# A change to a kernel

A Trainium2 kernel in raw Bass. Each change is traced through the code before it is run; then its result is given, and at the end why.

## The inputs

From the reference program:

~~~python
kernel_name = 'mk_gnn_preln_d2_gnn_r32_1899d2'
~~~

The reference program's inputs, by name, type and shape:

~~~text
x: float32 [3125, 64]
src: int32 [103125]
dst: int32 [103125]
edge_weight: float32 [103125]
L0_gnn_W0: float32 [64, 64]
L0_gnn_b0: float32 [64]
L0_gnn_W1: float32 [64, 64]
L0_gnn_b1: float32 [64]
L1_gnn_W1: float32 [128, 128]
L1_gnn_b1: float32 [128]
L1_gnn_W2: float32 [128, 64]
L1_gnn_b2: float32 [64]
~~~

## The kernel

This version passes the check below. Parts that the changes do not touch are left out, as marked.

~~~python
# ... lines 1 to 3 stand in the diff
N = 3125
F = 64
HID = 128
E = 103125
PN = 125
NB = N // PN
TE = 128
GT = 16
GE = GT * TE
NG = -(-E // GE)
PAIRS = (NG - 1) // 2
AHEAD = 2
TILES = (NG + AHEAD) * GT
LAST = -(-(E - (NG - 1) * GE) // TE)
NS = 128
FIELDS = 5
CB = 7
EB = 26
DB = EB // 2
ROUNDS = 12
assert NG == 4 * (ROUNDS + 1) - 1
CHUNKS = [range(b, min(b + CB, NB)) for b in range(0, NB, CB)]
W = 72
HW = W // 2
HR = 3 * HW
NV = -(-N // W)
NW = N + W
SECOND = 6
PRIMED = 2
# ... lines 33 to 39 stand in the diff
def gnn_kernel(nc, x, src_t, dst_t, w_t, dst_row, w0T, b0, w1T, b1, W1, eb1, W2, eb2, out):
    f32, bf16, i32 = mybir.dt.float32, mybir.dt.bfloat16, mybir.dt.int32
    ALU = mybir.AluOpType
    ACT = mybir.ActivationFunctionType
    X = mybir.AxisListType.X
    ctx = ExitStack()
    with ctx:
        def sb(name, shape, dt=f32):
            return ctx.enter_context(nc.sbuf_tensor(name, shape, dt))
        def sem(name):
            return ctx.enter_context(nc.semaphore(name))
        xt_d = nc.dram_tensor("xt_table", (N, F), f32, kind="Internal").ap()
        p_d = nc.dram_tensor("p_table", (N, HID), f32, kind="Internal").ap()
        qf_d = nc.dram_tensor("q_full", (N, HID), f32, kind="Internal").ap()
        off_d = nc.dram_tensor("offset_rows", (NG, GE), bf16, kind="Internal").ap()
        slot_d = nc.dram_tensor("slot_rows", (NG + AHEAD, 2 * EB * NS), bf16, kind="Internal").ap()
        a_d = nc.dram_tensor("adjacency", (NG, 128, NB * W), f32, kind="Internal").ap()
        q_d = nc.dram_tensor("q_table", (NW, 3 * HID), bf16, kind="Internal").ap()
        dstT = sb("dstT", [128, TILES])
        wT = sb("wT", [128, TILES])
        offT = sb("offT", [128, TILES])
        x_sb = sb("x_sb", [PN, NB, F])
        A = sb("A", [PN, NB, F])
        Bw = sb("Bw", [128, NB * F])
        Cw = sb("Cw", [128, NB * F])
        HTw = sb("HTw", [128, NB * 128])
        B = Bw[0:PN, :].rearrange("p (b f) -> p b f", b=NB)
        C = Cw[0:PN, :].rearrange("p (b f) -> p b f", b=NB)
        HT = HTw[0:F + 1, 0:NB * PN].rearrange("f (b p) -> f b p", b=NB)
        aggTw = sb("aggTw", [128, NW])
        RT = sb("RT", [HID, NW])
        degree = RT[0:1, :]
        w0_sb = sb("w0_sb", [F, F])
        w1_sb = sb("w1_sb", [F, F])
        W1a = sb("W1a", [F, HID])
        W1b = sb("W1b", [F + 1, HID])
        W1ab = sb("W1ab", [F + 1, HID])
        W2_sb = sb("W2_sb", [HID, F])
        yb = sb("yb", [128, 2, F])
        ZQ = sb("ZQ", [W, 3 * HID], bf16)
        ysq = sb("ysq", [128, 2, F])
        b2b = sb("b2b", [128, F])
# ... lines 82 to 85 left out
        before = sb("before", [128, 128], bf16)
# ... lines 87 to 101 left out
        rows = sb("rows", [128, 12, NB])
        arg = sb("arg", [128, NB])
        ans = sb("ans", [128, NB])
# ... lines 105 to 134 left out
        PQ = carve(NB * HID)[0:PN].rearrange("p (b h) -> p b h", h=HID)
        P3 = carve(NB * 3 * HID // 2, bf16, PN).rearrange("p (b c h) -> p b c h", c=3, h=HID)
# ... lines 137 to 145 left out
        OTs = [carve(NB * NS // 2, bf16, PN).rearrange("p (b s) -> p b s", s=NS) for _ in range(2)]
        Os = [carve(NB * W).rearrange("p (b w) -> p b w", w=W) for _ in range(2)]
        end = at[0]
        OTd = [[v.bitcast(bf16).rearrange("p (b s) -> p b s", s=NS) for v in pair] for pair in (
            (HTw[0:HR, 0:NB * NS // 2], HTw[0:HR, NB * NS // 2:NB * NS]),
            (A[0:HR, :, :].rearrange("p b f -> p (b f)"), aggTw[0:HR, GE // 2:GE // 2 + NB * NS // 2]))]
        src_bc, dst_bc = Bw[0:PN, :].bitcast(bf16), Cw[0:HR, :].bitcast(bf16)
        Hs = arena[:, 0:NB * HID].rearrange("p (b h) -> p b h", h=HID)
        at[0] = early
        Q3 = carve(NB * 3 * HID // 2, bf16, PN).rearrange("p (b c h) -> p b c h", c=3, h=HID)
        assert at[0] <= early + 2 * GT * (HID + W)
        at[0] = early + 2 * GT * (HID + W)
        RQ = carve(NB * HID, parts=PN).rearrange("p (b h) -> p b h", h=HID)
        at[0] = end - 2 * NB * W - NB * NS
        QF = carve(NB * HID, parts=PN).rearrange("p (b h) -> p b h", h=HID)
# ... lines 161 to 168 left out
        PS = ctx.enter_context(nc.psum_tensor("PS", [128, 4096], f32))
        MU = PS[0:PN, 0:NB * F].rearrange("p (b f) -> p b f", b=NB)
# ... lines 171 to 185 left out
        sums_ps = [PS[0:PN, o:o + NB * F].rearrange("p (b f) -> p b f", b=NB) for o in (2048, 2048 - F)]
        edges_in, x_in, weights_in = sem("edges_in"), sem("x_in"), sem("weights_in")
        consts_set = sem("consts_set")
        vec = sem("vec")
        asked, answered = sem("asked"), sem("answered")
        base_ps, table_set = sem("base_ps"), sem("table_set")
        ranks_set, ranks_ps, ranks_checked = sem("ranks_set"), sem("ranks_ps"), sem("ranks_checked")
        norm_in, ht_ps, ht_set, mu_ps = sem("norm_in"), sem("ht_ps"), sem("ht_set"), sem("mu_ps")
# ... lines 194 to 197 left out
        square_asked, square_set = sem("square_asked"), sem("square_set")
        xt_set, xt_stored = sem("xt_set"), sem("xt_stored")
# ... lines 200 to 288 left out
        def _(sp):
# ... lines 290 to 292 left out
            sp.dma_start(yb[:, 0, :], b0.partition_broadcast(128)).then_inc(weights_in, 16)
            sp.dma_start(yb[:, 1, :], b1.partition_broadcast(128)).then_inc(weights_in, 16)
# ... lines 295 to 329 left out
            def store_table(l):
                sp.wait_ge(xt_set, l + 1)
                sp.dma_start(xt_d.rearrange("(p b) f -> p b f", b=NB), A[:, :, :]).then_inc(xt_stored, 16)
# ... lines 333 to 354 left out
            def load_q(dest, base, done):
                for part in range(3):
                    sp.dma_start(dest[HW * part:HW * part + HW, :, :],
                                 q_d[bass.ds(base, W), HID * part:HID * part + HID]
                                 .rearrange("(a n) h -> n a h", a=2)).then_inc(done, 16)
# ... lines 360 to 370 left out
            def load_slots(j, c):
# ... lines 372 to 375 left out
                sp.dma_start(src_bc, row[0:NB * NS].partition_broadcast(PN)).then_inc(slots_in, 16)
# ... lines 377 to 398 left out
            sp.dma_start(out.rearrange("(p b) f -> p b f", b=NB), A[:, :, :]).then_inc(out_stored, 16)
# ... lines 400 to 403 left out
        def _(pool):
# ... lines 405 to 417 left out
            pool.affine_select(out=before[:, :], in_=before[:, :], compare_op=ALU.is_ge, fill=0.0,
# ... lines 419 to 422 left out
            pool.memset(aggTw[:, :], 0.0).then_inc(agg_cleared, 1)
            def any_gather(i, table, dest):
                with pool.Fori(0, NG) as g:
                    pool.wait_ge(any_idx[i], 16 * (g + 1))
                    pool.wait_ge(any_rows[i], nth(g - 1))
                    pool.sem_inc(begun, 1)
                    for t in range(GT):
                        pool.indirect_dma_start(dest[:, t, :], None, table[:, :],
                                                bass.IndirectOffsetOnAxis(ap=idx[0][:, t:t + 1], axis=0))\
                            .then_inc(any_gathered[i], 16)
                    if i == 2:
                        pool.wait_ge(any_qidx[i], nth(g))
                        pool.sem_inc(begun, 1)
                        for t in range(GT):
                            pool.indirect_dma_start(GP[1][:, t, :], None, qf_d[:, :],
                                                    bass.IndirectOffsetOnAxis(ap=idx[1][:, t:t + 1], axis=0))\
                                .then_inc(any_gathered_q[i], 16)
            def gather(j, c, first):
                i, k = step_of(j, c), c
                tiles = LAST if is_last(j, c) else GT
                pool.wait_ge(idx_in[k], 8 * (i - k) + 16)
                pool.wait_ge(relu_set, nth(2 * (i - 2) + 1))
                pool.sem_inc(begun, 1)
                for t in range(tiles):
                    pool.indirect_dma_start(GP[k][:, t, :], None, p_d[:, :],
                                            bass.IndirectOffsetOnAxis(ap=idx[k][:, t:t + 1], axis=0))\
                        .then_inc(gathered[k], 16)
            fast = in_order(pool, 1)
            for l in range(2):
                if l == 1:
                    with pool.If(fast == 1):
                        pool.wait_ge(folded_ps, 1)
                        pool.wait_ge(rows_ps, 1)
                        pool.memset(degree, 0.0).then_inc(agg_cleared, 1)
                        pool.memset(aggTw[:, :], 0.0).then_inc(agg_cleared, 1)
                with pool.If(fast == 0):
                    pool.wait_ge(xt_stored, 16 * (l + 1))
                    any_gather(l, xt_d, G)
            pool.wait_ge(p_stored, 16)
            with pool.If(fast == 0):
                pool.wait_ge(qf_stored, 16)
# ... lines 464 to 481 stand in the diff
                nc.scalar.activation(dst, source, ACT.Square).then_inc(square_set, 1)
            def copy_ht():
                sc.wait_ge(ht_ps, 1)
                for c in range(0, NB, 4):
                    n = min(4, NB - c)
                    ps = PS[0:F, 128 * c:128 * c + 500][:, 0:PN * n].rearrange("f (b p) -> f b p", b=n)
                    last = nc.scalar.activation(HT[0:F, c:c + n, :], ps, ACT.Copy)
                return last
            def take_slots(g, k):
                sc.wait_ge(slots_done, nth(g))
                sc.wait_ge(onehots_set, nth(g - 2))
                nc.scalar.activation(slot_dst[:, bass.ds(g, 1), :], slots_ps[:, 1:2, 0:NB], ACT.Copy)
                nc.scalar.activation(slots[k][:, :, :, :].rearrange("p f b d -> p (f b) d"),
                                     slots_ps.rearrange("p f b -> p (f b)").unsqueeze(2)
                                     .broadcast_to([128, FIELDS * EB, 2]), ACT.Copy).then_inc(slots_set, 1)
            def take_rows(g, k):
                sc.wait_ge(row_done, nth(g))
                sc.wait_ge(row_saved, nth(g - 2))
                nc.scalar.activation(slot_row[k][:, :], row_t_ps, ACT.Copy).then_inc(row_set, 1)
            def evict(g, k, n):
                take_slots(g + 1, 1 - k)
                take_rows(g + 1, 1 - k)
                sc.wait_ge(saved, nth(g - 2))
                sc.wait_ge(applied, nth(g - 2))
                for c, bs in enumerate(CHUNKS):
# ... lines 507 to 524 stand in the diff
                        take_slots(0, 0)
                        take_rows(0, 0)
                        groups(sc, evict)
                    fast = in_order(sc, 1)
                if l == 0:
                    sc.wait_ge(folded_ps, 1)
                    for c in range(0, N, 500):
                        n = min(500, N - c)
                        last = nc.scalar.activation(HT[0:F, :, c // NB:(c + n) // NB],
                                                    fold_ps[c // 500][:, 0:n].rearrange("f (p b) -> f b p", b=NB),
# ... lines 535 to 544 stand in the diff
                ps = PS[0:F, 128 * c:128 * c + 500][:, 0:PN * n].rearrange("f (b p) -> f b p", b=n)
                last = nc.scalar.activation(HT[0:F, c:c + n, :], ps, ACT.Copy)
            last.then_inc(ht_set, 1)
            sc.wait_ge(p_ps, 1)
            nc.scalar.activation(PQ, PS[0:PN, 0:NB * HID].rearrange("p (b h) -> p b h", b=NB),
                                 ACT.Copy).then_inc(p_set, 1)
            sc.wait_ge(p_set, 1)
            nc.scalar.activation(P3[:, :, 0, :], PQ, ACT.Copy).then_inc(parts_set, 1)
            sc.wait_ge(q_ps, 1)
            nc.scalar.activation(QF, PS[0:PN, 0:NB * HID].rearrange("p (b h) -> p b h", b=NB),
                                 ACT.Copy).then_inc(q_set, 1)
            sc.wait_ge(q_set, 1)
            nc.scalar.activation(Q3[:, :, 0, :], QF, ACT.Copy).then_inc(parts_set, 1)
            for i, (whole, parts) in enumerate(((PQ, P3), (RQ, Q3))):
                sc.wait_ge(rest_set, i + 1)
                nc.scalar.activation(parts[:, :, 1, :], whole, ACT.Copy).then_inc(parts_set, 1)
            sc.wait_ge(rest_set, 3)
            nc.scalar.activation(P3[:, :, 2, :], PQ, ACT.Copy).then_inc(p3_set, 1)
            sc.wait_ge(rest_set, 4)
            nc.scalar.activation(Q3[:, :, 2, :], RQ, ACT.Copy).then_inc(q3_set, 1)
            sc.wait_ge(self_ps, 1)
            for c in range(0, NB, 4):
                n = min(4, NB - c)
                ps = PS[:, 128 * c:128 * c + 500][:, 0:PN * n].rearrange("f (b p) -> f b p", b=n)
                last = nc.scalar.activation(RT[:, 0:N].rearrange("f (p b) -> f b p", b=NB)[:, c:c + n, :],
                                            ps, ACT.Relu)
            last.then_inc(self_set, 1)
            def relu_gathered(j, c):
                i, k = step_of(j, c), c
                sc.wait_ge(sum_done, nth(i - 2))
                for half in range(2):
                    sc.wait_ge(t_added, nth(2 * i + half))
                    part = slice(8 * half, 8 * half + 8)
                    nc.scalar.activation(H[k][:, part, :], GP[k][:, part, :], ACT.Relu).then_inc(relu_set, 1)
            def relu_slots(j, c):
                m = step_of(j, c)
                sc.wait_ge(s_sum_done, nth(m - 1))
                for q, bs in enumerate(QUADS):
                    sc.wait_ge(s_t_done, nth(len(QUADS) * m + q))
                    nc.scalar.activation(Hs[:, bs[0]:bs[-1] + 1, :], ts_ps[q % 2][:, 0:len(bs), :], ACT.Relu)\
                        .then_inc(s_relu_set, 1)
            def relu_step(j, c, first):
                if not first:
                    relu_gathered(*back(j, c))
                if not is_last(j, c):
                    relu_slots(j, c)
            with sc.If(fast == 1):
                sc.wait_ge(q_stored, 16)
                sc.wait_ge(p3_set, 1)
                rounds(sc, relu_step)
                relu_gathered(ROUNDS, 1)
# ... lines 596 to 611 stand in the diff
            def squares_ready():
                ve.wait_ge(square_set, n_square[0])
            P_ = slice(0, PN)
            def row(i):
                return rows[P_, i, :]
            a_, s_ = arg[P_, :], ans[P_, :]
            SS, S, NX, ATN, T, Q_, Z, T1, T2, T3, AC, BC = range(12)
            def tt(o, i, j, op):
# ... lines 620 to 660 stand in the diff
                link(ve.tensor_reduce(row(T1), source, X, ALU.add))
                ts(row(T1), row(T1), 1.0 / F, ALU.mult)
                tt(dst, source, wide(row(T1)), ALU.subtract)
                tt(C[:, :, :], dst, dst, ALU.mult)
                link(ve.tensor_reduce(row(T2), C[:, :, :], X, ALU.add))
                ask(ve.tensor_scalar(a_, row(T2), 1.0 / F, 1e-5, ALU.mult, ALU.add))
                link(ve.reciprocal(row(T1), s_))
                link(ve.scalar_tensor_tensor(dst, dst, 0.0, wide(row(T1)), ALU.max, ALU.mult))
# ... lines 669 to 715 stand in the diff
            ve.wait_ge(consts_set, 13)
            link(ve.tensor_copy(dstT[:, :], dstI))
            ve.tensor_copy(ramp[:, :], rampi[:, :])
            link(ve.tensor_copy(rampb[:, :], rampi[:, :]))
            ve.tensor_copy(ramp1b[:, :], ramp[:, 1:1 + W])
            ve.tensor_tensor(ident2[:, :], ident[:, 0:F], ident[:, F:2 * F], ALU.add)
            ve.tensor_copy(slot_of, rampb[:, 0:NS].unsqueeze(2).broadcast_to([128, NS, GT]))
            ve.tensor_copy(colp[:, :], colpi[:, :])
            link(ve.tensor_copy(vtab[:, :], vtabi[:, :]))
            for a in range(2):
                ts(halfp[:, 2 + a:3 + a], colp[:, :], float((a + 1) * HW), ALU.is_ge, -float(HW), ALU.mult)
            tt(halfp[:, 2:3], halfp[:, 2:3], halfp[:, 3:4], ALU.add)
            tt(halfp[:, 0:1], halfp[:, 2:3], colp[:, :], ALU.add)
            ts(halfp[:, 1:2], halfp[:, 0:1], float(HW), ALU.add)
            ts(halfp[:, 2:4], halfp[:, 0:2], 1.0, ALU.add)
            def twice(table):
                return table.unsqueeze(2).broadcast_to([128, TILES, 2])
            link(ve.tensor_copy(u[0], srcI))
            ts(ui, u[0], 1.0 / NB, ALU.mult)
            link(ve.tensor_copy(u[1], ui))
            link(ve.scalar_tensor_tensor(u[0], u[1], -float(NB), u[0], ALU.mult, ALU.add))
            ts(u[2], u[0], 0.0, ALU.is_lt)
            ts(u[3], u[0], float(NB), ALU.is_ge)
            tt(u[3], u[3], u[2], ALU.subtract)
            tt(u[1], u[1], u[3], ALU.add)
            link(ve.scalar_tensor_tensor(u[0], u[3], -float(NB), u[0], ALU.mult, ALU.add))
            ts(u[2], dstT[:, :], 0.0, ALU.is_ge)
            link(ve.scalar_tensor_tensor(u[0], u[0], 1.0, u[2], ALU.add, ALU.mult))
            ts(bktT, twice(u[0]), -1.0, ALU.add)
            ve.wait_ge(off_in, 16)
            ts(flag[0:NG, 5:6], row_i[:, 0:1], 0.0, ALU.max)
            ve.tensor_scalar(row_b, row_i, flag[0:NG, 5:6], None, ALU.subtract).then_inc(off_set, 1)
            ve.wait_ge(off_set, 1)
            ve.wait_ge(base_ps, 1)
            link(ve.tensor_scalar(basef[:, :], PS[:, 3584:3584 + NG + AHEAD], 0.0, None, ALU.max))
            tt(offT[:, :].rearrange("p (g t) -> p g t", t=GT), dstT[:, :].rearrange("p (g t) -> p g t", t=GT),
               basef[:, :].unsqueeze(2).broadcast_to([128, NG + AHEAD, GT]), ALU.subtract)
            ve.tensor_copy(fieldT[:, :, 0, :], twice(u[1]))
            ts(fieldT[:, :, 1, :], twice(offT[:, :]), 1.0, ALU.add)
            link(ve.tensor_copy(fieldT[:, :, 2, :], twice(wT[:, :])))
            tt(u[0], wT[:, :], fieldT[:, :, 2, 0], ALU.subtract)
            link(ve.tensor_copy(fieldT[:, :, 3, :], twice(u[0])))
            tt(fieldT[:, :, 4, :], twice(u[0]), fieldT[:, :, 3, :], ALU.subtract)
            ts(u[2], offT[:, :], float(W), ALU.is_lt)
            link(ve.scalar_tensor_tensor(u[3], offT[:, :], 0.0, u[2], ALU.is_ge, ALU.mult))
            ve.tensor_reduce(flag[:, 0:1], u[3], X, ALU.add).then_inc(norm_in, 1)
            ve.wait_ge(base_ps, 2)
            link(ve.tensor_scalar(flag[:, 1:2], PS[:, 3072:3073], float(E), None, ALU.is_equal))
            link(ve.tensor_copy(oki[0:1, 0:1], flag[0:1, 1:2]))
            link(ve.memset(rankT, 0.0))
            ve.wait_ge(off_stored, 16)
            ve.tensor_copy(tabi[0:1, :], basef[0:1, :]).then_inc(table_set, 1)
            ve.wait_ge(x_in, 16)
            layer_norm(A[:, :, :], x_sb[:, :, :])
            ve.wait_ge(vec, n_vec[0])
# ... lines 771 to 789 stand in the diff
            def bucket_edges(g, k):
                ve.wait_ge(prefix_done, nth(g - 2))
                ve.wait_ge(field_set, nth(g - 2))
                ve.wait_ge(picked, nth(g - 2))
                nc.vector.tensor_tensor(BK[k].rearrange("p t (b d) -> p t b d", d=2), pairs(rampb[:, 0:EB], GT),
                                        bktT[:, bass.ds(g * GT, GT), :].unsqueeze(2).broadcast_to([128, GT, DB, 2]),
                                        ALU.is_equal).then_inc(bucket_set, 1)
            def edge_fields(g, k):
                ve.wait_ge(bucket_set, nth(g))
                ve.wait_ge(slots_done, nth(g - 2))
                shape = [128, GT, FIELDS, DB, 2]
                nc.vector.tensor_tensor(GF[k].rearrange("p t f (b d) -> p t f b d", d=2),
                                        BK[k].rearrange("p t (b d) -> p t b d", d=2).unsqueeze(2).broadcast_to(shape),
                                        fieldT[:, bass.ds(g * GT, GT), :, :].unsqueeze(3).broadcast_to(shape),
                                        ALU.mult).then_inc(field_set, 1)
            def pick(g, k):
                ve.wait_ge(prefix_done, nth(g))
                ve.wait_ge(bucket_set, nth(g))
                ve.wait_ge(rank_set, nth(g - 1))
                nc.vector.tensor_tensor(BP, BK[k], prefix_ps, ALU.mult).then_inc(picked, 1)
            def rank_edges(g):
                ve.wait_ge(picked, nth(g))
                with nc.allow_low_precision(reason="one term of each sum is not zero, and a rank below 256 is exact"):
                    nc.vector.tensor_reduce(rankT[:, bass.ds(g * GT, GT)], BP, X, ALU.add).then_inc(rank_set, 1)
            def rank_onehots(g, k):
                ve.wait_ge(slots_done, nth(g - 2))
                ve.wait_ge(rank_set, nth(g))
                nc.vector.tensor_tensor(S1[k], slot_of,
                                        rankT[:, bass.ds(g * GT, GT)].unsqueeze(1).broadcast_to([128, NS, GT]),
                                        ALU.is_equal).then_inc(slot1_set, 1)
            def slot_destinations(g, k):
                ve.wait_ge(slots_set, nth(g))
                nc.vector.tensor_tensor(OD.rearrange("p b (w d) -> p b w d", d=2), pairs(ramp1b[:, :], NB),
                                        slots[k][:, 1, 0:NB, :].unsqueeze(2).broadcast_to([128, NB, HW, 2]),
                                        ALU.is_equal).then_inc(dst1_set, 1)
            def slot_sources(g, k):
                ve.wait_ge(blocks_done[-1], nth(g - 2))
                nc.vector.tensor_tensor(OS[k].rearrange("p b (n d) -> p b n d", d=2), pairs(rampb[:, :], NB),
                                        slots[k][:, 0, 0:NB, :].unsqueeze(2).broadcast_to([128, NB, 64, 2]),
                                        ALU.is_equal)
            def slot_weights(g, k):
                ve.wait_ge(dst1_set, nth(g))
                for c in range(3):
                    last = nc.vector.tensor_tensor(
                        WD[k][:, c].rearrange("p b (w d) -> p b w d", d=2), OD.rearrange("p b (w d) -> p b w d", d=2),
                        slots[k][:, 2 + c, 0:NB, :].unsqueeze(2).broadcast_to([128, NB, HW, 2]), ALU.mult)
# ... lines 836 to 871 left out
            def second_layer():
                def body(g, _, n, k):
                    ve.wait_ge(cone_set, nth(g - 2))
                    nc.vector.tensor_copy(offb[k], offT[:, bass.ds(g * GT, GT)].unsqueeze(2)
                                          .broadcast_to([128, GT, 2])).then_inc(cdloc_set, 1)
# ... lines 877 to 879 left out
                    nc.vector.tensor_tensor(OC[k].rearrange("p t (w d) -> p t w d", d=2),
                                            rampb[:, 0:W].rearrange("p (w d) -> p w d", d=2).unsqueeze(1)
                                            .broadcast_to(shape),
                                            offb[k].unsqueeze(2).broadcast_to(shape),
# ... lines 884 to 894 left out
            def any_order(i):
# ... lines 896 to 906 left out
                with ve.Fori(0, NG) as g:
# ... lines 908 to 910 left out
                        nc.vector.tensor_scalar(idx[1][:, :], dstT[:, cols], 0.0, None, ALU.max)\
                            .then_inc(any_qidx[i], 1)
                        ve.wait_ge(any_gathered_q[i], 16 * GT * (g + 1))
                    ve.wait_ge(any_gathered[i], 16 * GT * (g + 1))
                    ve.wait_ge(any_sum[i], NV * g + PRIMED)
                    if i == 2:
                        nc.vector.tensor_tensor(GP[0], GP[0], GP[1], ALU.add).then_inc(any_dloc[i], 1)
                        ve.wait_ge(any_dloc[i], (NV + 1) * g + 1 + PRIMED)
                        nc.vector.tensor_scalar(H[0], GP[0], 0.0, None, ALU.max).then_inc(any_rows[i], 1)
                    else:
                        nc.vector.tensor_tensor(M[:, :, 0:F], G, wT[:, cols].unsqueeze(2)
                                                .broadcast_to([128, GT, F]), ALU.mult).then_inc(any_rows[i], 1)
                    with ve.Fori(0, NV) as v:
                        n = g * NV + v
                        ve.wait_ge(any_onehot[i], nth(n - 1))
                        nc.vector.tensor_scalar(dloc[0][:, :], dstT[:, cols], vtab[:, bass.ds(v, 1)], None,
                                                ALU.subtract).then_inc(any_dloc[i], 1)
                        ve.wait_ge(any_dloc[i], nth(n + (g + 1 if i == 2 else 0)))
                        ve.wait_ge(any_sum[i], nth(n - 1))
                        for t in range(GT):
                            last = nc.vector.tensor_scalar(O[0][:, t, :], ramp[:, 0:W], dloc[0][:, t:t + 1],
                                                           None, ALU.is_equal)
                        last.then_inc(any_onehot[i], 1)
                        ve.wait_ge(any_sum[i], nth(n))
                        ve.wait_ge(any_added[i], nth(n - 1))
                        if i < 2:
                            win = degree[:, bass.ds(v * W, W)]
                            nc.vector.tensor_tensor(win, win, any_ps[F:F + 1, :], ALU.add)
                        win = dest[:, bass.ds(v * W, W)]
                        nc.vector.tensor_tensor(win, win, source, ALU.add).then_inc(any_added[i], 1)
                ve.wait_ge(any_added[i], nth(NG * NV - 1))
            def check_ranks():
                link(ve.tensor_reduce(flag[:, 2:3], rankT, X, ALU.max))
                ve.tensor_scalar(flag[:, 3:4], flag[:, 2:3], float(NS - 1), None, ALU.is_le).then_inc(ranks_set, 1)
                ve.wait_ge(ranks_ps, 1)
                link(ve.tensor_scalar(flag[:, 4:5], PS[:, 3072:3073], 128.0, None, ALU.is_equal))
                link(ve.tensor_scalar(flag[:, 4:5], flag[:, 4:5], flag[:, 1:2], None, ALU.mult))
                ve.tensor_copy(oki[0:1, 1:2], flag[0:1, 4:5]).then_inc(ranks_checked, 1)
            def act_scales(l):
                ve.sem_inc(sums_set, 1)
                ve.wait_ge(rows_ps, l + 1)
# ... lines 952 to 971 stand in the diff
                    fast = in_order(ve, 0)
                    with ve.If(fast == 1):
                        ve.wait_ge(xt_set, 1)
                        ve.wait_ge(agg_cleared, 1)
                        first_layer()
                    check_ranks()
                    fast = in_order(ve, 1)
                else:
                    with ve.If(fast == 1):
                        ve.wait_ge(xt_set, 2)
                        ve.wait_ge(agg_cleared, 3)
                        second_layer()
                with ve.If(fast == 0):
                    any_order(l)
                act_scales(l)
            link(ve.scalar_tensor_tensor(A[:, :, :], sums_ps[1], 0.0, wide(row(S)), ALU.max, ALU.mult))
            tt(x_sb[:, :, :], x_sb[:, :, :], A[:, :, :], ALU.add)
            layer_norm(A[:, :, :], x_sb[:, :, :])
            ve.sem_inc(norm_in, 1)
            ve.wait_ge(counts_ps, 1)
            link(ve.tensor_copy(row(Z), PS[0:PN, 3584:3584 + NB]))
            ts(row(Z), row(Z), 1.0, ALU.add, 1.0, ALU.max)
            link(ve.reciprocal(row(Z), row(Z)))
            tt(x_sb[:, :, :], x_sb[:, :, :], b2b[P_, :].unsqueeze(1).broadcast_to([PN, NB, F]), ALU.add)
            link(ve.memset(RT[:, N:NW], 0.0))
            ve.wait_ge(p_stored, 16)
            for c in range(2):
                ve.wait_ge(parts_set, 2 * c + 1)
                ve.tensor_tensor(PQ, PQ, P3[:, :, c, :], ALU.subtract).then_inc(rest_set, 1)
                ve.wait_ge(parts_set, 2 * c + 2)
                ve.tensor_tensor(RQ, RQ if c else QF, Q3[:, :, c, :], ALU.subtract).then_inc(rest_set, 1)
            ve.wait_ge(self_set, 1)
            def destinations(j, c):
                i, k, g = step_of(j, c), c, f_group(j, c)
                ve.wait_ge(onehot_set, nth(i - 2))
                nc.vector.tensor_copy(dloc[k][:, :], offT[:, bass.ds(g * GT, GT)]).then_inc(dloc_set, 1)
                ve.wait_ge(dloc_set, nth(i))
                ve.wait_ge(sum_done, nth(i - 2))
                nc.vector.tensor_tensor(O[k], ramp[:, 0:W].unsqueeze(1).broadcast_to([128, GT, W]),
                                        dloc[k][:, :].unsqueeze(2).broadcast_to([128, GT, W]),
                                        ALU.is_equal).then_inc(onehot_set, 1)
# ... lines 1013 to 1017 left out
            def slot_rows(j, c):
# ... lines 1019 to 1021 left out
                nc.vector.tensor_scalar(OTs[k].rearrange("p b s -> p (b s)"), src_bc, colp[0:PN, :], None,
# ... lines 1023 to 1026 left out
                nc.vector.tensor_tensor(Os[k], ramp[:, 1:1 + W].unsqueeze(1).broadcast_to([128, NB, W]),
                                        slot_dst[:, bass.ds(g, 1), :].rearrange("p g b -> p (g b)")
                                        .unsqueeze(2).broadcast_to([128, NB, W]),
# ... lines 1030 to 1069 left out
            tt(A[:, :, :], MU, wide(row(Z)), ALU.mult)
            ve.tensor_tensor(A[:, :, :], A[:, :, :], x_sb[:, :, :], ALU.add).then_inc(fin_set, 1)
        @block.tensor
        def _(pe):
            mm = nc.tensor.matmul
            pe.wait_ge(primed, 1)
            def transposes():
                for b in range(NB):
                    last = nc.tensor.transpose(PS[0:F, 512 * (b // 4) + PN * (b % 4):
                                                  512 * (b // 4) + PN * (b % 4) + PN],
                                               A[:, b, :], ident[0:PN, 0:PN])
# ... lines 1081 to 1127 left out
            def apply(done, sums, adjacency):
                for b in range(NB):
                    half = slice(F * (b % 2), F * (b % 2) + F)
                    last = mm(sums[half, :], A[:, b, :], adjacency[0:PN, b, :], start=(b < 2), stop=(b >= NB - 2))
                last.then_inc(done, 1)
# ... lines 1133 to 1165 left out
            for l in range(2):
                if l == 0:
                    fast = in_order(pe, 0)
                    with pe.If(fast == 1):
# ... lines 1170 to 1173 left out
                        pe.wait_ge(xt_set, 1)
# ... lines 1175 to 1180 left out
                else:
                    with pe.If(fast == 1):
                        pe.wait_ge(xt_set, 2)
# ... lines 1184 to 1194 left out
                for b in range(NB):
                    last = mm(sums_ps[l][:, b, :], blocks[:, b, :], ident2[:, :], start=True, stop=True)
# ... lines 1197 to 1199 left out
            for b in range(NB):
                last = mm(PS[0:PN, 3584 + b:3585 + b], degree[:, 0:N].rearrange("f (p b) -> f b p", b=NB)[:, b, :],
# ... lines 1202 to 1206 left out
            for b in range(NB):
                last = mm(PS[0:PN, HID * b:HID * b + HID], HT[0:F, b, :], W1a[:, :], start=True, stop=True)
            last.then_inc(p_ps, 1)
            pe.wait_ge(p_set, 1)
            for b in range(NB):
                last = mm(PS[0:PN, HID * b:HID * b + HID], HT[:, b, :], W1b[:, :], start=True, stop=True)
            last.then_inc(q_ps, 1)
            pe.wait_ge(q_set, 1)
            for c in range(0, NB, 4):
                n = min(4, NB - c)
                o = PS[:, 128 * c:128 * c + PN * n]
# ... lines 1218 to 1289 left out
def kernel(**inputs):
    import numpy as np
    import concourse.bacc as bacc
    from concourse.bass_utils import run_bass_kernel_spmd as run
    def tiles(a, fill):
        flat = np.concatenate([np.asarray(a), np.full(TILES * TE - E, fill, np.asarray(a).dtype)])
        return flat, np.ascontiguousarray(flat.reshape(TILES, TE).T)
    dst_row, dst_t = tiles(inputs["dst"], -1)
    given = [
        ("x", inputs["x"]), ("src", tiles(inputs["src"], 0)[1]), ("dst", dst_t),
        ("weight", tiles(inputs["edge_weight"], 0)[1]), ("dst_row", dst_row),
        ("w0T", np.asarray(inputs["L0_gnn_W0"]).T), ("b0", inputs["L0_gnn_b0"]),
        ("w1T", np.asarray(inputs["L0_gnn_W1"]).T), ("b1", inputs["L0_gnn_b1"]),
# ... lines 1303 to 1315 left out
~~~

## The check

Each version is built for the chip and then run in the instruction-level simulator with its race detector on. The run must end, and the outputs must be finite and agree with the reference within bounds. A version can fail by a data race, a semaphore race, a deadlock, NaN or inf, wrong values, a read of memory that it has not written, or a refusal by the build. The simulator fills memory that was never written with NaN and refuses most reads of bytes that still belong to an earlier tile.

## Change 1, to the kernel above

~~~diff
--- before.py
+++ after.py
@@ -1,3 +1,4 @@
+import math
 import concourse.bass as bass
 from concourse import mybir
 from contextlib import ExitStack
@@ -33,7 +34,7 @@
 QUADS = [range(b, min(b + 4, NB)) for b in range(0, NB, 4)]
 MIN_NORM = 1e-15
 MAXNORM = 1.0 - 0.004
-CLIP = 1.0 - 1e-07
+ATANH_MAXNORM = math.atanh(MAXNORM)
 ARENA = 30928
 ARTANH = [1.0 / k for k in (13, 11, 9, 7, 5, 3)]
 SMALL = 0.3
@@ -464,18 +465,19 @@
                 any_gather(2, p_d, GP[0])
             with pool.If(fast == 1):
                 rounds(pool, gather)
-        Y_FUNCS = [ACT.Sqrt, ACT.Tanh, ACT.Sqrt]
-        EXP_FUNCS = [ACT.Sqrt, ACT.Tanh, ACT.Sqrt]
-        LINEAR_FUNCS = [ACT.Sqrt, ACT.Ln, ACT.Sqrt, ACT.Tanh, ACT.Sqrt]
-        LOG_FUNCS = [ACT.Sqrt, ACT.Sqrt, ACT.Ln]
         @block.scalar
         def _(sc):
-            done = {"answers": 0, "squares": 0}
-            def answer(funcs):
-                for fn in funcs:
-                    done["answers"] += 1
-                    sc.wait_ge(asked, done["answers"])
-                    nc.scalar.activation(ans[0:PN, :], arg[0:PN, :], fn).then_inc(answered, 1)
+            done = {"asked": 0, "answers": 0, "squares": 0}
+            def answer(fn):
+                done["asked"] += 1
+                done["answers"] += 1
+                sc.wait_ge(asked, done["asked"])
+                nc.scalar.activation(ans[0:PN, :], arg[0:PN, :], fn).then_inc(answered, 1)
+            def answer_tanh():
+                answer(ACT.Sqrt)
+                sc.wait_ge(answered, done["answers"])
+                done["answers"] += 1
+                nc.scalar.activation(arg[0:PN, :], ans[0:PN, :], ACT.Tanh).then_inc(answered, 1)
             def square(dst, source):
                 done["squares"] += 1
                 sc.wait_ge(square_asked, done["squares"])
@@ -507,18 +509,18 @@
                     sc.wait_ge(blocks_done[c], nth(g))
                     nc.scalar.activation(AB[k][:, bs[0]:bs[-1] + 1, :], blocks_ps[c], ACT.Copy)\
                         .then_inc(blocks_set[c], 1)
-            answer([ACT.Sqrt])
+            answer(ACT.Sqrt)
             sc.wait_ge(primed, 1)
             sc.wait_ge(consts_set, 13)
             copy_ht().then_inc(ht_set, 1)
-            answer(Y_FUNCS)
-            answer(EXP_FUNCS)
+            answer(ACT.Sqrt)
+            answer_tanh()
             for l in range(2):
                 sc.wait_ge(mu_ps, l + 1)
                 square(B[:, :, :], MU)
-                answer(LINEAR_FUNCS)
-                square(B[:, :, :], A[:, :, :])
-                answer(LOG_FUNCS)
+                answer_tanh()
+                answer(ACT.Sqrt)
+                answer(ACT.Ln)
                 if l == 0:
                     fast = in_order(sc, 0)
                     with sc.If(fast == 1):
@@ -535,10 +537,10 @@
                                                     ACT.Relu)
                     last.then_inc(ht_set, 1)
                 square(B[:, :, :], sums_ps[l])
-                answer(EXP_FUNCS)
-                answer([ACT.Sqrt, ACT.Ln])
-                answer(EXP_FUNCS)
-            answer([ACT.Sqrt])
+                answer(ACT.Sqrt)
+                if l == 1:
+                    answer_tanh()
+            answer(ACT.Sqrt)
             sc.wait_ge(h1_ps, 1)
             for c in range(0, NB, 4):
                 n = min(4, NB - c)
@@ -596,16 +598,21 @@
         @block.vector
         def _(ve):
             n_vec = [0]
-            n_ask = [0]
+            n_ask, n_answer = [0], [0]
             n_square = [0]
             def link(ins):
                 n_vec[0] += 1
                 ins.then_inc(vec, 1)
                 ve.wait_ge(vec, n_vec[0])
-            def ask(expr):
+            def post(expr):
                 n_ask[0] += 1
                 expr.then_inc(asked, 1)
-                ve.wait_ge(answered, n_ask[0])
+            def take():
+                n_answer[0] += 1
+                ve.wait_ge(answered, n_answer[0])
+            def ask(expr):
+                post(expr)
+                take()
             def ask_square():
                 n_square[0] += 1
                 ve.sem_inc(square_asked, 1)
@@ -620,41 +627,16 @@
                 link(ve.tensor_tensor(o, i, j, op))
             def ts(o, i, c1, op1, c2=None, op2=ALU.bypass):
                 link(ve.tensor_scalar(o, i, c1, c2, op1, op2))
-            def norm(o, ss):
+            def clamp_scale(o, ss):
                 ask(ve.tensor_scalar(a_, ss, MIN_NORM, None, ALU.max))
-                link(ve.tensor_copy(o, s_))
-            def over(o, num, den):
-                link(ve.reciprocal(row(T1), den))
-                tt(o, num, row(T1), ALU.mult)
-            def expmap(s, ss):
-                norm(row(T2), ss)
-                ask(ve.tensor_copy(a_, row(T2)))
-                over(s, s_, row(T2))
-            def project(s, ss):
-                tt(row(T2), s, s, ALU.mult)
-                tt(row(T2), row(T2), ss, ALU.mult)
-                norm(row(T3), row(T2))
-                link(ve.reciprocal(row(T1), row(T3)))
-                ts(row(T1), row(T1), MAXNORM, ALU.mult, 1.0, ALU.min)
-                tt(s, s, row(T1), ALU.mult)
-            def artanh_ratio(o, n):
-                ts(row(T3), n, CLIP, ALU.min)
-                ts(row(T1), row(T3), -1.0, ALU.mult, 1.0, ALU.add)
-                link(ve.reciprocal(row(T1), row(T1)))
-                ts(row(T2), row(T3), 1.0, ALU.add)
-                ask(ve.tensor_tensor(a_, row(T1), row(T2), ALU.mult))
-                link(ve.reciprocal(row(T1), n))
-                link(ve.scalar_tensor_tensor(row(T1), s_, 0.5, row(T1), ALU.mult, ALU.mult))
-                tt(row(T2), row(T3), row(T3), ALU.mult)
-                ts(o, row(T2), ARTANH[0], ALU.mult)
-                for c in ARTANH[1:]:
-                    link(ve.scalar_tensor_tensor(o, o, c, row(T2), ALU.add, ALU.mult))
-                ts(o, o, 1.0, ALU.add)
-                ts(row(T2), row(T3), SMALL, ALU.is_lt)
-                tt(o, o, row(T2), ALU.mult)
-                ts(row(T2), row(T3), SMALL, ALU.is_ge)
-                tt(row(T1), row(T1), row(T2), ALU.mult)
-                tt(o, o, row(T1), ALU.add)
+                link(ve.reciprocal(row(T1), s_))
+                ts(o, row(T1), ATANH_MAXNORM, ALU.mult, 1.0, ALU.min)
+            def tanh_scale(o, norm, ss):
+                ask(ve.tensor_scalar(a_, ss, MIN_NORM, None, ALU.max))
+                link(ve.reciprocal(row(T1), s_))
+                take()
+                ts(norm, a_, MAXNORM, ALU.min)
+                tt(o, norm, row(T1), ALU.mult)
             def wide(r):
                 return r.unsqueeze(2).broadcast_to([PN, NB, F])
             def layer_norm(dst, source):
@@ -669,47 +651,55 @@
             def linear(l):
                 y = yb[P_, l, :].unsqueeze(1).broadcast_to([PN, NB, F])
                 y2 = y2s[P_, l:l + 1]
+                tt(row(T), row(S), row(S), ALU.mult)
+                ask_square()
                 ve.wait_ge(mu_ps, l + 1)
                 tt(C[:, :, :], MU, y, ALU.mult)
-                ask_square()
                 link(ve.tensor_reduce(row(Z), C[:, :, :], X, ALU.add))
                 squares_ready()
                 link(ve.tensor_reduce(row(Q_), B[:, :, :], X, ALU.add))
-                tt(row(T), row(S), row(S), ALU.mult)
-                tt(row(T1), row(T), row(SS), ALU.mult)
-                norm(row(NX), row(T1))
-                artanh_ratio(row(ATN), row(NX))
-                tt(row(T1), row(T), row(Q_), ALU.mult)
-                norm(row(T), row(T1))
-                ask(ve.tensor_tensor(a_, row(T), row(ATN), ALU.mult))
-                over(row(T), s_, row(T))
+                tt(row(T2), row(T), row(Q_), ALU.mult)
+                tanh_scale(row(T), row(NX), row(T2))
                 tt(row(T), row(T), row(S), ALU.mult)
-                project(row(T), row(Q_))
-                tt(row(T1), row(T), row(T), ALU.mult)
-                tt(row(T1), row(T1), row(Q_), ALU.mult)
-                ts(row(BC), row(T1), -1.0, ALU.mult, 1.0, ALU.add)
-                tt(row(T2), row(T), row(Z), ALU.mult)
-                ts(row(T2), row(T2), 2.0, ALU.mult, 1.0, ALU.add)
-                link(ve.scalar_tensor_tensor(row(T3), row(T1), y2, row(T2), ALU.mult, ALU.add))
-                ts(row(T3), row(T3), MIN_NORM, ALU.max)
-                link(ve.reciprocal(row(T3), row(T3)))
-                link(ve.scalar_tensor_tensor(row(AC), row(T2), y2, row(T), ALU.add, ALU.mult))
-                tt(row(AC), row(AC), row(T3), ALU.mult)
-                tt(row(BC), row(BC), row(T3), ALU.mult)
+                tt(row(SS), row(NX), row(NX), ALU.mult)
+                tt(row(T3), row(T), row(Z), ALU.mult)
+                ts(row(T3), row(T3), 2.0, ALU.mult, 1.0, ALU.add)
+                link(ve.scalar_tensor_tensor(row(T1), row(SS), y2, row(T3), ALU.mult, ALU.add))
+                ts(row(T1), row(T1), MIN_NORM, ALU.max)
+                link(ve.reciprocal(row(T1), row(T1)))
+                link(ve.scalar_tensor_tensor(row(AC), row(T3), y2, row(T), ALU.add, ALU.mult))
+                ts(row(BC), row(SS), -1.0, ALU.mult, 1.0, ALU.add)
+                tt(row(AC), row(AC), row(T1), ALU.mult)
+                tt(row(BC), row(BC), row(T1), ALU.mult)
+                tt(row(T1), row(AC), row(Q_), ALU.mult)
+                tt(row(T2), row(BC), row(Z), ALU.mult)
+                link(ve.scalar_tensor_tensor(row(T1), row(T2), 2.0, row(T1), ALU.mult, ALU.add))
+                tt(row(T1), row(T1), row(AC), ALU.mult)
+                tt(row(T2), row(BC), row(BC), ALU.mult)
+                link(ve.scalar_tensor_tensor(row(T2), row(T2), y2, row(T1), ALU.mult, ALU.add))
+                ask(ve.tensor_scalar(a_, row(T2), MIN_NORM, None, ALU.max))
+                ts(row(NX), s_, MAXNORM, ALU.min)
+                ts(row(T2), row(NX), -1.0, ALU.mult, 1.0, ALU.add)
+                link(ve.reciprocal(row(T2), row(T2)))
+                link(ve.reciprocal(row(T1), s_))
+                post(ve.scalar_tensor_tensor(a_, row(NX), 1.0, row(T2), ALU.add, ALU.mult))
+                tt(row(T3), row(NX), row(NX), ALU.mult)
+                ts(row(ATN), row(T3), ARTANH[0], ALU.mult)
+                for c in ARTANH[1:]:
+                    link(ve.scalar_tensor_tensor(row(ATN), row(ATN), c, row(T3), ALU.add, ALU.mult))
+                link(ve.scalar_tensor_tensor(row(ATN), row(ATN), 1.0, row(NX), ALU.add, ALU.mult))
+                ts(row(T2), row(NX), SMALL, ALU.is_lt)
+                tt(row(ATN), row(ATN), row(T2), ALU.mult)
+                ts(row(T2), row(NX), SMALL, ALU.is_ge, 0.5, ALU.mult)
+                take()
+                tt(row(T2), row(T2), s_, ALU.mult)
+                tt(row(ATN), row(ATN), row(T2), ALU.add)
+                tt(row(ATN), row(ATN), row(T1), ALU.mult)
+                tt(row(AC), row(AC), row(ATN), ALU.mult)
+                tt(row(BC), row(BC), row(ATN), ALU.mult)
                 tt(A[:, :, :], MU, wide(row(AC)), ALU.mult)
                 tt(C[:, :, :], y, wide(row(BC)), ALU.mult)
-                tt(A[:, :, :], A[:, :, :], C[:, :, :], ALU.add)
-                ask_square()
-                squares_ready()
-                link(ve.tensor_reduce(row(Q_), B[:, :, :], X, ALU.add))
-                link(ve.memset(row(S), 1.0))
-                project(row(S), row(Q_))
-                tt(row(T2), row(S), row(S), ALU.mult)
-                tt(row(T2), row(T2), row(Q_), ALU.mult)
-                norm(row(NX), row(T2))
-                artanh_ratio(row(ATN), row(NX))
-                tt(row(S), row(S), row(ATN), ALU.mult)
-                ve.tensor_tensor(A[:, :, :], A[:, :, :], wide(row(S)), ALU.mult).then_inc(xt_set, 1)
+                ve.tensor_tensor(A[:, :, :], A[:, :, :], C[:, :, :], ALU.add).then_inc(xt_set, 1)
             ve.memset(HT[F:F + 1, :, :], 1.0).then_inc(consts_set, 1)
             ve.memset(ZQ[:, :], 0.0).then_inc(consts_set, 1)
             ve.wait_ge(edges_in, 48)
@@ -771,19 +761,17 @@
             ve.sem_inc(norm_in, 1)
             tt(C[:, :, :], A[:, :, :], A[:, :, :], ALU.mult)
             link(ve.tensor_reduce(row(SS), C[:, :, :], X, ALU.add))
+            clamp_scale(row(S), row(SS))
             ve.wait_ge(weights_in, 16 * 9)
             tt(W1ab[0:F, :], W1a[:, :], W1b[0:F, :], ALU.add)
             link(ve.tensor_copy(W1ab[F:F + 1, :], W1b[F:F + 1, :]))
             tt(ysq[:, :, :], yb[:, :, :], yb[:, :, :], ALU.mult)
             link(ve.memset(row(Q_), 1.0))
             link(ve.tensor_reduce(rows[P_, Q_, 0:2], ysq[P_, :, :], X, ALU.add))
-            expmap(row(S), row(Q_))
-            project(row(S), row(Q_))
-            tt(yb[P_, :, :], yb[P_, :, :], rows[P_, S, 0:2].unsqueeze(2).broadcast_to([PN, 2, F]), ALU.mult)
+            tanh_scale(row(T), row(NX), row(Q_))
+            tt(yb[P_, :, :], yb[P_, :, :], rows[P_, T, 0:2].unsqueeze(2).broadcast_to([PN, 2, F]), ALU.mult)
             tt(ysq[P_, :, :], yb[P_, :, :], yb[P_, :, :], ALU.mult)
             link(ve.tensor_reduce(y2s[P_, :], ysq[P_, :, :], X, ALU.add))
-            expmap(row(S), row(SS))
-            project(row(S), row(SS))
             ve.wait_ge(primed, 1)
             def pairs(ap, n):
                 return ap.rearrange("p (n d) -> p n d", d=2).unsqueeze(1).broadcast_to([128, n, ap.shape[1] // 2, 2])
@@ -952,20 +940,14 @@
                 ask_square()
                 squares_ready()
                 link(ve.tensor_reduce(row(Q_), B[:, :, :], X, ALU.add))
-                link(ve.scalar_tensor_tensor(C[:, :, :], sums_ps[l], 0.0, B[:, :, :], ALU.is_gt, ALU.mult))
-                link(ve.tensor_reduce(row(SS), C[:, :, :], X, ALU.add))
-                expmap(row(S), row(Q_))
-                project(row(S), row(Q_))
-                tt(row(T2), row(S), row(S), ALU.mult)
-                tt(row(T2), row(T2), row(Q_), ALU.mult)
-                norm(row(NX), row(T2))
-                artanh_ratio(row(ATN), row(NX))
-                tt(row(ATN), row(S), row(ATN), ALU.mult)
-                tt(row(T3), row(ATN), row(ATN), ALU.mult)
-                tt(row(Q_), row(T3), row(SS), ALU.mult)
-                expmap(row(S), row(Q_))
-                project(row(S), row(Q_))
-                tt(row(S), row(S), row(ATN), ALU.mult)
+                clamp_scale(row(S), row(Q_))
+                if l == 1:
+                    link(ve.scalar_tensor_tensor(C[:, :, :], sums_ps[l], 0.0, B[:, :, :], ALU.is_gt, ALU.mult))
+                    link(ve.tensor_reduce(row(SS), C[:, :, :], X, ALU.add))
+                    tt(row(T), row(S), row(S), ALU.mult)
+                    tt(row(SS), row(SS), row(T), ALU.mult)
+                    tanh_scale(row(T), row(NX), row(SS))
+                    tt(row(S), row(S), row(T), ALU.mult)
             for l in range(2):
                 linear(l)
                 if l == 0:
~~~

### Trace

1. Diff, in order.
 - `import math`, `ATANH_MAXNORM` replaces `CLIP`.
 - Scalar queue: the function lists go. `answer(fn)` counts `asked` and `answers` apart. `answer_tanh` does a Sqrt and then Tanh from `ans` into `arg`.
 - The scalar sequence of answers is shortened, with one square per layer removed.
 - Vector queue: `ask` splits into `post` and `take`. `clamp_scale` and `tanh_scale` replace `norm`, `over`, `expmap`, `project`, `artanh_ratio`.
 - `linear` is rewritten. `ask_square` moves above the `mu_ps` wait, and `xt_set` moves to the final A+C add.
 - Setup: `clamp_scale` comes before the `weights_in` wait; the bias scale uses rows T and NX.
 - `act_scales` is shortened, with a tail for l == 1 only.

2. Do asks and answers pair up? Vector order: layer_norm 1 ask; clamp_scale 1; bias tanh_scale 1 ask, 2 answers. Per layer, `linear` has tanh_scale, one Sqrt ask and one post. `act_scales` has one ask, plus tanh_scale at l == 1. The last layer_norm has one.
 Scalar order: Sqrt; Sqrt; tanh; then tanh, Sqrt, Ln, Sqrt; then tanh, Sqrt, Ln, Sqrt, tanh; Sqrt.
 `asked` reaches 1, 2, 3, then 4 to 7, then 8 to 12, then 13 on both sides. `answered` reaches 1, 2, 4, then 6, 7, 8, 9, then 11, 12, 13, 14, 16, then 17. The Vector takes count the same, and each function meets its own ask.

3. Does `answer_tanh` race on `ans` or `arg`? For the bias, Sqrt makes `answered` 3. The scalar queue waits for 3 itself, so its own read-after-write is covered. Tanh then reads `ans` while Vector runs `ve.reciprocal(row(T1), s_)`; both only read SBUF. Tanh writes `arg`, and Vector reads `a_` only after `take()` at 4. The next `ans` write waits for the next `asked`, which follows the linked reciprocal. Only the scalar queue increments `answered`, in order. Closed.

4. Does `post` leave something open? It writes `a_` from NX and T2 after the Sqrt answer was taken, and both earlier reads of `s_` are linked before it. T2 is overwritten later on the same strict-FIFO queue, after many linked instructions. `s_` is read again only after `take()`. Ln writes `ans` after `asked`, which posts on completion of that instruction. No open pair.

5. Can the earlier `clamp_scale` ask deadlock? Scalar answer 2 comes after `primed`, `consts_set` 13 and `ht_ps`. Vector has already given its two `consts_set` increments and its `norm_in` increment for the normalised rows. The work now behind the ask is W1ab, ysq and the bias scale, which signal through `vec` and, for the bias scale's own ask, `asked`, as printed. The weight DMAs printed for sp wait for nothing of Vector's. The setter of `primed` is left out, but the old scalar queue waited on it before its second answer too, and Vector's own `primed` wait still comes after. No cycle shows.

6. Squares: Vector asks one in `linear` and one in `act_scales`; scalar does `square(B, MU)` and `square(B, sums_ps[l])`. Counts run 1 to 4 on both. Could the early ask let scalar overwrite B too soon? At l == 1 the last reads of B in `act_scales(0)` are linked before, and scalar still waits for `mu_ps` l + 1 itself. Closed.

7. The same move has another effect. Formerly `tt(C, MU, y)` was linked, and only then came `ask_square()`, so the two reads of MU were serial. Now both queues wake on `mu_ps`: scalar reads MU for Square while Vector reads MU for C. MU is `PS[0:PN, 0:1600]`, banks 0 to 3, all quadrants. Is that a fault? The Trainium skill's PSUM page lists ScalarE and VectorE reads of one bank and quadrant among colliding pairs on the chip. Nothing printed separates them. The judge here is the simulator's race detector, though: both accesses only read, no data can differ between orders, and whether it counts two reads as a bank conflict is not shown. It stays as the open risk.

8. Are the removed waits needed? The second square of `linear` and its `squares_ready` ordered only B and A reads that no longer exist. The final add `A + C` carries `xt_set`, and the queues shown that use A wait for it. The preceding writes of A and C are linked. C is not linked after that add, but no printed queue writes Cw before the table is ready.

9. Values. The old code took expmap, project, then artanh over norm. With n the norm, artanh(min(tanh n, MAXNORM))/n is min(1, ATANH_MAXNORM/n), which is `clamp_scale`; atanh(0.996) is about 3.1. In `linear`, T2 = S²·Q is |mx|², NX = min(tanh, MAXNORM), T = NX/|mx|·S, and SS = NX². That matches the projected point.

10. Möbius add: T3 = 1 + 2TZ, T1 = SS·y2 + T3, AC = (T3 + y2)T/T1, BC = (1 − SS)/T1. The squared norm AC(AC·Q + 2BC·Z) + BC²·y2 is formed in that order and clamped before Sqrt. The series gives (poly + 1)·NX below 0.3 and 0.5·ln((1+NX)/(1−NX)) above. The ln argument is at most about 499, and 1 − NX is at least 0.004, so nothing is infinite. Multiplying by 1/`s_` folds project into the log.

11. Layer 0 of `act_scales` drops the exp and log after relu. The relu of a vector whose norm is at most ATANH_MAXNORM stays within it, so the clamp would be 1 and S stands. At l == 1, SS·S² is the relu norm squared, and S·T is the expmap scale. The final `A = relu(sums)*S` fits.

12. Are rows initialised and kept? Row Q_ is set to 1.0 and its first two columns reduced before tanh_scale, so T and NX are written over all 25 columns. S from `clamp_scale` is untouched by the bias code, which writes Q_, T, NX, T1, and reaches `linear(0)`. The new operands are SBUF rows with immediates or the `[P, 1]` `y2`, all legal on Vector.

13. Counts, dataflow and algebra close. The riskiest new access is the concurrent Scalar and Vector read of MU; it is ordered after the PE write by each queue's own `mu_ps` wait, and neither side writes PSUM. The forecast is a pass, with a bank conflict as the main way to be wrong.

Verdict before the run: it passes the check (chance of passing: 72 in 100).

### Result

The version failed with a data race.

~~~text
PsumBankConflict: PSUM bank conflict (core 0): Activation READ(PS) and the earlier DVE READ(PS) both use PSUM bank 0, partitions 0-31, and nothing orders them: the earlier instruction is DVE instruction #72 and engine Activation is only synchronized with DVE instructions through #71.
Prior Instruction I-1936 : DVE TensorTensor wait:S[mu_ps]>=1 out=[dt.float32@Cw_set:[[1600, 125], [1, 1600]]] in=[dt.float32@PS_set:[[4096, 125], [1, 1600]], dt.float32@yb_set:[[128, 125], [0, 25], [1, 64]]] op=AluOpType.mult  update:S[vec]++1
Current Instruction I-1424 : ACT Activation wait:S[square_asked]>=1 out=[dt.float32@Bw_set:[[1600, 125], [1, 1600]]] in=[dt.float32@PS_set:[[4096, 125], [1, 1600]], 0, 1, 0] func=ActivationFunctionType.Square  update:S[square_set]++1
~~~

## Trying a fix

Step 7 found this. DVE #72, `tt(C[:, :, :], MU, y, ALU.mult)`, waits on `mu_ps` and meets Activation's Square in bank 0, partitions 0-31; Activation is synchronized only through DVE #71. The square request must follow the linked product, so `ask_square()` alone moves back below it.

~~~diff
--- before.py
+++ after.py
@@ -653,7 +653,7 @@
                 y2 = y2s[P_, l:l + 1]
                 tt(row(T), row(S), row(S), ALU.mult)
-                ask_square()
                 ve.wait_ge(mu_ps, l + 1)
                 tt(C[:, :, :], MU, y, ALU.mult)
+                ask_square()
                 link(ve.tensor_reduce(row(Z), C[:, :, :], X, ALU.add))
                 squares_ready()
~~~

`tt` waits for its own `vec` increment, so the `square_asked` increment now follows the end of the MU read, in both layers. `squares_ready()` still keeps the next MU read behind Square. No count changes, and Activation still waits for `mu_ps` itself, so no cycle arises. The `sums_ps` reads in `act_scales` are already separated. What remains is a fault in the shortened arithmetic or in left-out lines that the early stop hid. Chance of passing: 88 in 100.

The patched version passed the check.

The pass confirms that the order of the two MU reads was the fault and that the shortened arithmetic and the new counts hold in the simulator; the patched version was not run on a chip. The patch cures the fault and gives up only the overlap of Square with the MU product. Keeping the early `ask_square()` and moving `squares_ready()` above the product, still behind the `mu_ps` wait, would also separate the reads.

## Why change 1 failed

The rule that decides is the one in the Trainium skill's PSUM page: two different engines must not access one bank and quadrant together, reads included. Before the change, `ask_square()` stood after the linked product, so its increment of `square_asked` followed that product's completion.

A run on the chip would go wrong when the reads overlap: that page measured ScalarE-read with VectorE-read raising `PSUM_COLLISION`, status 1004, with mostly wrong data in the colliding readers.

The trace in hindsight. Step 7 reached the exact pair and cited the right rule, then discounted it: "both accesses only read, no data can differ between orders". That assumed a bank conflict is a data-order question. The page it cited says colliding reads raise an error and mostly return wrong data, and the check reports the conflict as a data race. "Nothing printed separates them" was already the finding.

Step 13 then rested its forecast of a pass on each queue's own `mu_ps` wait and on neither side writing PSUM, though it kept a bank conflict as the main way to be wrong. That wait orders each reader after TensorE's write; it leaves the two readers unordered with each other.

Step 6 tested the early ask only for the overwrite of B, and that part holds. The recounts of step 2, `asked` to 13 and `answered` to 17, are correct. The trace named no second fault, and the patched version showed none.

To carry over. When a signal to another engine is moved above a PSUM access, check whether both engines can then touch the same bank and quadrant at once, and count two reads as a conflict. A shared wait on the producer orders neither reader against the other.
